# A change to a kernel

A Trainium2 kernel in raw Bass. Each change is traced through the code before it is run; then its result is given, and at the end why.

## The inputs

From the reference program:

~~~python
kernel_name = 'mk_conv_preact_d2_conv_nchw192_r2_73b36b'
_drawn_inputs = setup_inputs
def setup_inputs(seed: int=0):
    np.random.seed(seed)
    _w = jnp.asarray
    def _rec_inputs():
        import jax
        import jax.numpy as jnp
        _gk = jax.random.key(seed)
        x = -0.0001836 + 1 * jax.random.normal(jax.random.fold_in(_gk, 1), (4, 96, 128, 128), jnp.float32)
        return x
    x = _rec_inputs()
    def _L0_conv_setup():
        import jax, jax.numpy as jnp
        import numpy as np
        B, C, H, W = (8, 96, 128, 128)
        def _dwconv(x, w, pad):
            return jax.lax.conv_general_dilated(x, w, window_strides=(1, 1), padding=[(pad, pad), (pad, pad)], dimension_numbers=('NCHW', 'OIHW', 'NCHW'), feature_group_count=x.shape[1])
        key = jax.random.key(seed)
        k1, k2, k3, k4, k5 = jax.random.split(key, 5)
        x = jax.random.normal(k1, (B, C, H, W), dtype=jnp.float32)
        w1 = jax.random.normal(k2, (C, 1, 1, 1), dtype=jnp.float32) * 0.1
        w3 = jax.random.normal(k3, (C, 1, 3, 3), dtype=jnp.float32) * 0.1
        w5 = jax.random.normal(k4, (C, 1, 5, 5), dtype=jnp.float32) * 0.1
        alpha = jax.random.normal(k5, (4,), dtype=jnp.float32)
        return {'x': x, 'w1': w1, 'w3': w3, 'w5': w5, 'alpha': alpha}
    _L0_conv_all = _L0_conv_setup()
    _L0_conv_in = {k: v for k, v in _L0_conv_all.items() if k in ('w1', 'w3', 'w5', 'alpha')}
    del _L0_conv_all
    def _L1_conv_setup():
        import jax, jax.numpy as jnp
        import numpy as np
        from jax import lax
        key = jax.random.key(seed)
        k1, k2, k3 = jax.random.split(key, 3)
        B, C, H, W = (16, 96, 64, 64)
        x = jax.random.normal(k1, (B, C, H, W), dtype=jnp.float32)
        fan_in = 9.0
        bound = 1.0 / np.sqrt(fan_in)
        w = jax.random.uniform(k2, (1, 1, 3, 3), jnp.float32, -bound, bound)
        b = jax.random.uniform(k3, (1,), jnp.float32, -bound, bound)
        return {'x': x, 'w': w, 'b': b}
    _L1_conv_all = _L1_conv_setup()
    _L1_conv_in = {k: v for k, v in _L1_conv_all.items() if k in ('w', 'b')}
    del _L1_conv_all
    return {'x': x, 'L0_conv_w1': _L0_conv_in['w1'], 'L0_conv_w3': _L0_conv_in['w3'], 'L0_conv_w5': _L0_conv_in['w5'], 'L0_conv_alpha': _L0_conv_in['alpha'], 'L1_conv_w': _L1_conv_in['w'], 'L1_conv_b': _L1_conv_in['b']}
def setup_inputs(seed=0):
    import zlib
    import numpy as np
    out = dict(_drawn_inputs(seed))
    spreads = {}
    factors = {}
    for name, (base, spread) in spreads.items():
        noise = np.random.default_rng([zlib.crc32(name.encode()), seed]).standard_normal(out[name].shape)
        drawn = base * np.exp(spread * noise) if base else spread * noise
        out[name] = jnp.asarray(drawn.astype(out[name].dtype))
    for name, factor in factors.items():
        out[name] = (out[name] * factor).astype(out[name].dtype)
    return out
~~~

## The kernel

This version passes the check below. Parts that the changes do not touch are left out, as marked.

~~~python
import concourse.bass as bass
from concourse import mybir
from contextlib import ExitStack
def preact_conv_stack(nc: bass.Bass, x: bass.AP, w1: bass.AP, w3: bass.AP, w5: bass.AP, alpha: bass.AP,
                      w_b: bass.AP, b_b: bass.AP, out: bass.AP):
    fp32 = mybir.dt.float32
    fp16 = mybir.dt.float16
    bf16 = mybir.dt.bfloat16
    i32 = mybir.dt.int32
    ALU = mybir.AluOpType
    ACT = mybir.ActivationFunctionType
    AX = mybir.AxisListType
    NB, C, H, W = x.shape
    GROUPS = 32
    CG = C // GROUPS
    NU = GROUPS // 2
    P = H
    R = H // 2
    K5 = 5
    PAD = K5 // 2
    WP = W + 2 * PAD
    NM = 2 * K5
    TOEP = 2 * R - 1
    NK = C + 1
    GN_EPS = 1e-5
    SUB = CG * W
    ROW = NB * CG * WP
    EDGE = ROW - 2 * PAD
    HX, HY, HBIAS = 60, 18, 32
    HROWS = (HX, HBIAS + 3)
    FAR = (2, 1)
    TAPS = (range(K5), range(1, K5 - 1))
    NX = 6
    NF = 4
    G_SCALE = 256.0
    W_SCALE = 2.0 ** 14
    ONE = 2.0 ** 15
    X, Y = 0, 1
    LO, HI = slice(0, R), slice(R, P)
    HALVES = (LO, HI)
    ctx = ExitStack()
    with ctx:
        def sb(name, shape, dt=fp32):
            return ctx.enter_context(nc.sbuf_tensor(name, shape, dt))
        def sem(name):
            return ctx.enter_context(nc.semaphore(name))
        diag_dram = nc.dram_tensor("diag_scratch", [NK, TOEP * NM], fp16, kind="Internal").ap()
        edge_dram = [nc.dram_tensor(f"edge_scratch{s}", [2, 2, 2, 2, FAR[s], ROW], fp16, kind="Internal").ap() for s in (X, Y)]
        tap_dram = [nc.dram_tensor(f"tap_scratch{s}", [2, 2, 2, 2 * FAR[s] * len(TAPS[s]), ROW], fp16, kind="Internal").ap()
# ... lines 50 to 75 left out
        halo_w = [sb("halo_wX", [P, NU * CG, 2, R], fp16), sb("halo_wY", [P, 2, R], fp16)]
        band3_raw = sb("band3_raw", [P, R * NM], fp16)
        band3 = sb("band3", [P, R * NM], fp16)
        band_raw = sb("band_raw", [P, 2, CG, R * NM], fp16)
        band5 = sb("band5", [P, 2, CG, R * NM], fp16)
        xt = sb("xt", [P, NX, NB, CG, 2, W])
        gn_f = [sb(f"gn_f{s}", [P, NF, CG, 2, W]) for s in "XY"]
        gn = [sb(f"gn{s}", [P, 2, 2, 2, NB, CG, WP], fp16) for s in "XY"]
        gn_hi = [t[:, :, 0, :, :, :, :] for t in gn]
        gn_lo = [t[:, :, 1, :, :, :, :] for t in gn]
        halo = [sb(f"halo{s}", [P, 2, NB, CG, WP], fp16) for s in "XY"]
        stats = sb("stats", [P, 2, NB, 2, 6])
# ... lines 88 to 91 left out
        g_mul = sb("g_mul", [P, 2, 2 * NB])
        g_add = sb("g_add", [P, 2, 2 * NB])
        ps = ctx.enter_context(nc.psum_tensor("ps", [P, CG, 2, 4 * W], fp32))
        ps_s = ctx.enter_context(nc.psum_tensor("ps_s", [P, 4 * W], fp32))
        ps_t = ctx.enter_context(nc.psum_tensor("ps_t", [P, 4 * W], fp32))
# ... lines 97 to 102 left out
        ident_ready = sem("ident_ready")
        picks_zero = sem("picks_zero")
        halo_w_zero = sem("halo_w_zero")
        halo_zero = sem("halo_zero")
        k_step = sem("k_step")
        picks_ready = sem("picks_ready")
        halo_w_made = sem("halo_w_made")
        halo_w_ready = sem("halo_w_ready")
        k_first_out = sem("k_first_out")
        k_out = sem("k_out")
        const_ready = sem("const_ready")
        pads_zero = sem("pads_zero")
        flipped = sem("flipped")
        band3_in = sem("band3_in")
        flip3_done = sem("flip3_done")
        x_first_in = [sem(f"x_first_in{b}") for b in range(NB)]
        x_in = [sem(f"x_in{r}") for r in range(NX)]
        band_in = [sem(f"band_in{p}") for p in range(2)]
        stored = [sem(f"stored{r}") for r in range(NX)]
        edges_landed = [sem(f"edges_landed{s}") for s in "XY"]
        edges_spread_out = [sem(f"edges_spread_out{s}") for s in "XY"]
        halo_in = [[sem(f"halo_in{s}{p}") for p in range(2)] for s in "XY"]
        conv_done = [sem("conv1_done"), sem("conv2_done")]
        evac_done = [sem("evac1_done"), sem("evac2_done")]
        stats_done = sem("stats_done")
# ... lines 128 to 132 left out
        norm_step = sem("norm_step")
        affine_ready = sem("affine_ready")
        hi_done = [sem(f"hi_done{s}") for s in "XY"]
        lo_done = [sem(f"lo_done{s}") for s in "XY"]
        NORM_OPS = 9
        WARM_UP = 11
        LAST = NU - 1
        LAG = 2
        PERIODS = NU + LAG
        block = ctx.enter_context(nc.Block())
        def x_landed(n):
            return 128 * (n // NX + 1) - (128 if n % NX == 0 else 0)
        def halo_landed(n):
            return 64 * (n // 2 + 1)
        def edges_out(eng, s, i):
            p = i % 2
            pitch = gn[s][0:1, 0, 0, 0, 0, 0, :].ap[0][0]
            eng.wait_ge(lo_done[s], NB * (i + 1))
            eng.wait_ge(hi_done[s], NB * (i + 1))
            for side in range(2):
                if s == X:
                    for g in range(2):
                        row = R * g + (0, R - 2)[side]
                        src = gn[s][row:row + 2, p, :, 1 - side, :, :, :].rearrange("r h b c w -> r h (b c w)")
                        eng.dma_start(edge_dram[s][p, g, :, side, :, :].rearrange("h r e -> r h e"), src).then_inc(edges_landed[s], 16)
                else:
                    row = (0, R - 1)[side]
                    src = gn[s][row:row + 1, p, :, 1 - side, :, :, :]
                    eng.dma_start(edge_dram[s][p, :, :, side, 0, :],
                                  bass.AP(src.tensor, src.offset, [[R * pitch, 2], [2 * ROW, 2], [1, ROW]]))\
                       .then_inc(edges_landed[s], 16)
        def edges_spread(eng, s, i):
            p = i % 2
            taps = TAPS[s]
            eng.wait_ge(edges_landed[s], (64, 32)[s] * (i + 1))
            src = edge_dram[s][p, 0, 0, 0, 0:1, :]
            dst = tap_dram[s][p, 0, 0, 0:1, :]
            rows = 8 * FAR[s]
            eng.dma_start(bass.AP(dst.tensor, dst.offset, [[len(taps) * ROW, rows], [ROW, len(taps)], [1, EDGE]]),
                          bass.AP(src.tensor, src.offset + taps[0], [[ROW, rows], [1, len(taps)], [1, EDGE]]))\
               .then_inc(edges_spread_out[s], 16)
        def edges_in(eng, s, i):
            p = i % 2
            n = 2 * FAR[s] * len(TAPS[s])
            eng.wait_ge(edges_spread_out[s], 16 * (i + 1))
            if i >= 2:
                eng.wait_ge(conv_done[s], 4 * CG * (i - 1))
            for g in range(2):
                eng.dma_start(halo[s][R * g:R * g + 2 * n, p, :, :, :].rearrange("r b c w -> r (b c w)")[:, 0:EDGE],
                              tap_dram[s][p, g, :, :, 0:EDGE].rearrange("h r e -> (h r) e")).then_inc(halo_in[s][p], 16)
                eng.dma_start(halo[s][R * g + 2 * n:R * g + 3 * n, p, :, :, :].rearrange("r b c w -> r (b c w)")[:, 0:EDGE],
                              tap_dram[s][p, g, 0, :, 0:EDGE]).then_inc(halo_in[s][p], 16)
        def load_x(eng, n, b, done):
            for g in range(2):
                c = 2 * CG * n + CG * g
                eng.dma_start(xt[HALVES[g], n % NX, b, :, :, :].rearrange("p c e w -> p (c e) w"),
                              x[b, c:c + CG, :, :].rearrange("c (e p) w -> p (c e) w", e=2)).then_inc(done, 16)
        def store(eng, n, b):
            for g in range(2):
                c = 2 * CG * n + CG * g
                eng.dma_start(out[b, c:c + CG, :, :].rearrange("c (e p) w -> p (c e) w", e=2),
                              xt[HALVES[g], n % NX, b, :, :, :].rearrange("p c e w -> p (c e) w"))\
                   .then_inc(stored[n % NX], 16)
        @block.sync
        def _(sp):
            with nc.allow_non_contiguous_dma(reason="a few small weights"):
                sp.dma_start(k_w1[0:C, :], w1.rearrange("c a h w -> c (a h w)")).then_inc(k_in, 16)
                sp.dma_start(k_w5[0:C, :, :], w5.rearrange("c a h w -> c (a h) w")).then_inc(k_in, 16)
                sp.dma_start(k_w3[C:NK, :, :], w_b.rearrange("c a h w -> c (a h) w")).then_inc(k_in, 16)
                sp.dma_start(k_b[C:NK, :], b_b.rearrange("(a n) -> a n", a=1)).then_inc(k_in, 16)
            def load_band(k):
                for g in range(2):
                    rows = diag_dram[2 * CG * k + CG * g:2 * CG * k + CG * g + 1, :]
                    sp.dma_start(band_raw[HALVES[g], k % 2, :, :],
                                 bass.AP(rows.tensor, rows.offset, [[NM, R], [TOEP * NM, CG], [1, R * NM]]))\
                      .then_inc(band_in[k % 2], 16)
# ... lines 209 to 215 left out
            for rows in HALVES:
                sp.dma_start(band3_raw[rows, :], bass.AP(shared.tensor, shared.offset, [[NM, R], [1, R * NM]]))\
                  .then_inc(band3_in, 16)
            load_band(1)
            for b in range(NB):
                load_x(sp, 2, b, x_in[2])
            edges_out(sp, X, 0)
            edges_spread(sp, X, 0)
            edges_in(sp, X, 0)
            sp.wait_ge(halo_zero, 3)
            for j in range(PERIODS):
                if j >= 3:
                    sp.wait_ge(evac_done[Y], CG * (j - 2))
                    for b in range(NB):
                        store(sp, j - 3, b)
                if 2 <= j:
                    edges_out(sp, Y, j - 2)
                if j + 2 < NU:
                    sp.wait_ge(flipped, j + 1)
                    load_band(j + 2)
                if 2 <= j:
                    edges_spread(sp, Y, j - 2)
                if j + 3 < NU:
                    if j >= 3:
                        sp.wait_ge(stored[(j - 3) % NX], 128 * ((j - 3) // NX + 1))
                    for b in range(NB):
                        load_x(sp, j + 3, b, x_in[(j + 3) % NX])
                if 2 <= j:
                    edges_in(sp, Y, j - 2)
                if j + 1 < NU:
                    edges_out(sp, X, j + 1)
                    edges_spread(sp, X, j + 1)
                    edges_in(sp, X, j + 1)
            for n in range(PERIODS - 3, NU):
                sp.wait_ge(evac_done[Y], CG * (n + 1))
                for b in range(NB):
                    store(sp, n, b)
            for r in range(NX):
                sp.wait_ge(stored[r], 128 * ((LAST - r) // NX + 1))
        @block.tensor
        def _(pe):
# ... lines 257 to 264 left out
            def conv(s, i, c):
                p = i % 2
                taps = TAPS[s]
                parts = [(t, m, gn_hi[s]) for t in taps for m in (t, K5 + t)] + [(t, t, gn_lo[s]) for t in taps]
                if c == 0:
                    pe.wait_ge(hi_done[s], NB * (i + 1))
                    if s == X:
                        pe.wait_ge(flipped, i + 1)
                    elif i == 0:
                        pe.wait_ge(flip3_done, 1)
                if s == X and i >= 3:
                    pe.wait_ge(evac_done[Y], CG * (i - 3) + c + 1)
                elif s == X and i >= 1:
                    pe.wait_ge(evac_done[X], CG * (i - 1) + c + 1)
                elif s == Y:
                    pe.wait_ge(evac_done[X], CG * min(i + LAG, LAST) + c + 1)
                    if i + LAG > LAST:
                        pe.wait_ge(evac_done[Y], CG * (i - 1) + c + 1)
                for n, (t, m, src) in enumerate(parts):
                    if c == 0 and src is gn_lo[s] and t == taps[0]:
                        pe.wait_ge(lo_done[s], NB * (i + 1))
                    def band(rows, half):
                        return band5[rows, p, c, m::NM] if s == X else band3[rows, m::NM]
                    tiles(s, c, band, lambda rows, half: src[rows, p, half, :, c, t:t + W], n == 0, False)
            def edge(s, i, c):
                if c == 0:
                    pe.wait_ge(halo_in[s][i % 2], halo_landed(i))
                def used(rows):
                    return slice(rows.start, rows.start + HROWS[s])
                tiles(s, c, lambda rows, half: halo_w[s][used(rows), CG * i + c, half, :] if s == X else halo_w[s][used(rows), half, :],
                      lambda rows, half: halo[s][used(rows), i % 2, :, c, 0:W], False, True)
            def mean_product(n):
                if n > 0:
                    pe.wait_ge(var_read, n)
                pe.wait_ge(stats_done, n + 1)
                for rows in HALVES:
                    nc.tensor.matmul(ps_s[rows, 0:8 * NB], ones_mean[rows, :],
                                     stats[rows, :, :, :, :].rearrange("h s b e (d t) -> h (s b e d) t", d=2)[:, :, 1],
                                     start=True, stop=True).then_inc(mean_done, 1)
            def var_product(n):
                pe.wait_ge(dev_done, n + 1)
                for rows in HALVES:
                    nc.tensor.matmul(ps_s[rows, 0:24 * NB], ones_var[rows, :],
                                     stats[rows, :, :, :, :].rearrange("h s b e t -> h (s b e t)"),
                                     start=True, stop=True).then_inc(var_done, 1)
            def halo_weights():
                pe.wait_ge(ident_ready, 3)
                pe.wait_ge(picks_ready, 9)
                for g, rows in enumerate(HALVES):
                    def of_half(t):
                        return t[:, 0:C].rearrange("k (a g c) -> k a g c", g=2, c=CG)[:, :, g, :]
                    for q in range(4):
                        nc.tensor.matmul(ps[rows, 2, 1, 64 * q:64 * q + NU * CG], pick_x[:, q, :], of_half(ident),
                                         start=True, stop=True)
                    for q in range(3):
                        nc.tensor.matmul(ps[rows, 2, 1, 256 + 4 * q:257 + 4 * q], pick_y[:, q, :], ident[:, C:NK],
                                         start=True, stop=True)
                    nc.tensor.matmul(ps[rows, 2, 1, 320:320 + NU * CG], k_unscale[:, :], of_half(identb),
                                     start=True, stop=True)
                    nc.tensor.matmul(ps[rows, 2, 1, 320 + NU * CG:321 + NU * CG], k_unscale[:, :], identb[:, C:NK],
                                     start=True, stop=True).then_inc(halo_w_made, 1)
            pe.wait_ge(const_ready, 3)
            for _ in range(WARM_UP):
                nc.tensor.matmul(ps[LO, 2, 0, 0:R], ones_mean[LO, :], ones_mean[LO, :], start=True, stop=True)
            halo_weights()
            mean_product(0)
            var_product(0)
            pe.wait_ge(pads_zero, 8)
            def whole(s, i, c):
                conv(s, i, c)
                edge(s, i, c)
            for i in range(PERIODS):
                if i == 0:
                    for c in range(CG):
                        if c == 2:
                            pe.wait_ge(halo_w_ready, 9)
                        conv(X, i, c)
                    for c in range(CG):
                        edge(X, i, c)
                elif i < NU:
                    for c in range(CG):
                        whole(X, i, c)
                if i < LAG:
                    mean_product(i + 1)
                    var_product(i + 1)
                else:
                    whole(Y, i - LAG, 0)
                    whole(Y, i - LAG, 1)
                    if i < NU:
                        mean_product(i + 1)
                    whole(Y, i - LAG, 2)
                    if i < NU:
                        var_product(i + 1)
        @block.scalar
        def _(act):
            with nc.allow_non_contiguous_dma(reason="a few small weights"):
                act.dma_start(k_w3[0:C, :, :], w3.rearrange("c a h w -> c (a h) w")).then_inc(k_in, 16)
                act.dma_start(k_alpha[0:C, :], alpha.rearrange("(a n) -> a n", a=1).to_broadcast([C, 4])).then_inc(k_in, 16)
            for b in range(NB):
                load_x(act, 0, b, x_first_in[b])
            for b in range(NB):
                load_x(act, 1, b, x_in[1])
            act.wait_ge(const_ready, 3)
            nc.scalar.activation(warm[:, :], eps_t[:, :], ACT.Sqrt)
            def root(n):
                act.wait_ge(norm_step, NORM_OPS * n + 4)
                nc.scalar.activation(std[:, :], var[:, :], ACT.Sqrt, bias=eps_t[:, 0:1]).then_inc(std_done, 1)
            def normalize(s, i, n, at):
                act.wait_ge(affine_ready, n + 1)
                if i == 0:
                    act.wait_ge(pads_zero, 8)
                if i >= 2:
                    act.wait_ge(conv_done[s], 4 * CG * (i - 1))
                for b in range(NB):
                    k = NB * i + b
                    by = dict(bias=g_add[:, n % 2, at + b:at + b + 1], scale=g_mul[:, n % 2, at + b:at + b + 1])
                    src = xt[:, i % NX, b, :, :, :]
                    if k >= NF:
                        act.wait_ge(lo_done[s], k - NF + 1)
                    nc.scalar.activation(gn_f[s][:, k % NF, :, :, :], src, ACT.Identity, **by)
                    nc.scalar.activation(gn_hi[s][:, i % 2, :, b, :, PAD:PAD + W].rearrange("p e c w -> p c e w"), src,
                                         ACT.Identity, **by).then_inc(hi_done[s], 1)
            def halo_weights():
                act.wait_ge(halo_w_made, 2)
                act.wait_ge(halo_w_zero, 1)
                nc.scalar.copy(unscale[:, :], ps[:, 2, 1, 320:321 + NU * CG]).then_inc(halo_w_ready, 1)
                made = ps[:, 2, 1, 0:256].rearrange("p (q n) -> p n q", q=4)
                for q in range(4):
                    nc.scalar.copy(halo_w[X][:, :, (1, 1, 0, 0)[q], (0, 1, R - 2, R - 1)[q]], made[:, 0:NU * CG, q])\
                      .then_inc(halo_w_ready, 1)
                for q, half, at in ((0, 1, slice(0, 1)), (2, 1, slice(1, R)), (1, 0, slice(R - 1, R)), (2, 0, slice(0, R - 1))):
                    nc.scalar.copy(halo_w[Y][:, half, at], ps[:, 2, 1, 256 + 4 * q:257 + 4 * q].to_broadcast([P, at.stop - at.start]))\
                      .then_inc(halo_w_ready, 1)
            root(0)
            normalize(X, 0, 0, 0)
            halo_weights()
            normalize(X, 1, 0, NB)
            for j in range(1, NU + 1):
                root(j)
                if j + 1 < NU:
                    normalize(X, j + 1, j, 0)
                normalize(Y, j - 1, j, NB)
        @block.vector
        def _(dve):
            for t in (k_w1[C:NK, :], k_w5[C:NK, :, :], k_alpha[C:NK, 0:2], k_alpha[C:NK, 3:4], k_b[0:C, :]):
                nc.vector.memset(t, 0.0).then_inc(k_rest, 1)
            nc.vector.memset(k_alpha[C:NK, 2:3], 1.0).then_inc(k_rest, 1)
            nc.vector.memset(ones_mean[:, :], 1.0 / (4 * R)).then_inc(const_ready, 1)
            nc.vector.memset(ones_var[:, :], 1.0 / (4 * R * SUB // 2)).then_inc(const_ready, 1)
            nc.vector.memset(eps_t[:, :], GN_EPS).then_inc(const_ready, 1)
            for s in (X, Y):
                for p in range(2):
                    for at in (0, PAD + W):
                        nc.vector.memset(gn[s][:, p, :, :, :, :, at:at + PAD].rearrange("h k e b c w -> h (k e b c) w"), 0.0)\
                          .then_inc(pads_zero, 1)
            nc.vector.memset(pick_x[:, :, :], 0.0).then_inc(picks_zero, 1)
            nc.vector.memset(pick_y[:, :, :], 0.0).then_inc(picks_zero, 1)
            def stats_of(at, i, b):
                flat = xt[:, i % NX, b, :, :, :].rearrange("p c e w -> p (c e w)")
                for e in range(2):
                    st = nc.vector.bn_stats(stats[:, at, b, e, :], flat[:, SUB * e:SUB * (e + 1)])
                return st
            halves = stats[:, :, :, :, :].rearrange("h s b e (d t) -> h (s b) (e d) t", d=2)[:, :, :, 1]
            def deviations(n):
                dve.wait_ge(mean_done, 2 * (n + 1))
                nc.vector.tensor_reduce(mean, ps_s[:, 0:8 * NB].rearrange("h (b e) -> h b e", e=4),
                                        AX.X, ALU.add).then_inc(norm_step, 1)
                dve.wait_ge(norm_step, NORM_OPS * n + 1)
                by_sub = dev.rearrange("h (b e) -> h b e", e=4)
                mean_of = mean.unsqueeze(2).to_broadcast([P, 2 * NB, 4])
                nc.vector.tensor_tensor(by_sub, halves, mean_of, ALU.subtract).then_inc(norm_step, 1)
                dve.wait_ge(norm_step, NORM_OPS * n + 2)
                nc.vector.tensor_tensor(halves, halves, mean_of, ALU.subtract).then_inc(norm_step, 1)
                dve.wait_ge(norm_step, NORM_OPS * n + 3)
                nc.vector.scalar_tensor_tensor(out=halves, in0=by_sub, scalar=float(SUB // 2), in1=halves,
                                               op0=ALU.mult, op1=ALU.mult).then_inc(dev_done, 1)
            def affine(n):
                dve.wait_ge(var_done, 2 * (n + 1))
                sums = ps_s[:, 0:24 * NB].rearrange("h (b e t) -> h b e t", e=4, t=3)[:, :, :, 1:3]
                nc.vector.tensor_reduce(var[:, :], sums, AX.XY, ALU.add).then_inc(norm_step, 1)
                dve.wait_ge(norm_step, NORM_OPS * n + 4)
                nc.vector.tensor_scalar(var_eps[:, :], var[:, :], GN_EPS, None, ALU.add).then_inc(var_read, 1)
                dve.wait_ge(std_done, n + 1)
                nc.vector.reciprocal(r0, std[:, :]).then_inc(norm_step, 1)
                dve.wait_ge(norm_step, NORM_OPS * n + 5)
                dve.wait_ge(var_read, n + 1)
                nc.vector.tensor_tensor(newton[:, :], r0, var_eps[:, :], ALU.mult).then_inc(norm_step, 1)
                dve.wait_ge(norm_step, NORM_OPS * n + 6)
                nc.vector.tensor_tensor(newton[:, :], r0, newton[:, :], ALU.mult).then_inc(norm_step, 1)
                dve.wait_ge(norm_step, NORM_OPS * n + 7)
                nc.vector.tensor_scalar(newton[:, :], newton[:, :], -0.5 * G_SCALE, 1.5 * G_SCALE, ALU.mult, ALU.add)\
                  .then_inc(norm_step, 1)
                dve.wait_ge(norm_step, NORM_OPS * n + 8)
                if n >= 2:
                    dve.wait_ge(hi_done[X], NB * min(n, NU))
                if n >= 3:
                    dve.wait_ge(hi_done[Y], NB * (n - 2))
                nc.vector.tensor_tensor(g_mul[:, n % 2, :], r0, newton[:, :], ALU.mult).then_inc(norm_step, 1)
                dve.wait_ge(norm_step, NORM_OPS * n + 9)
                nc.vector.scalar_tensor_tensor(out=g_add[:, n % 2, :], in0=mean, scalar=-1.0, in1=g_mul[:, n % 2, :],
                                               op0=ALU.mult, op1=ALU.mult).then_inc(affine_ready, 1)
            def in_order(dst, src, n):
                return nc.vector.tensor_copy(dst.bitcast(i32).rearrange("h (c o m) -> h c o m", c=n, m=NM // 2),
                                             src.bitcast(i32).rearrange("h (c o m) -> h c o m", c=n, m=NM // 2)[:, :, ::-1, :])
            def flip(k):
                dve.wait_ge(band_in[k % 2], 32 * (k // 2 + 1))
                if k > 1:
                    dve.wait_ge(conv_done[X], 4 * CG * (k - 1))
                in_order(band5[:, k % 2, :, :].rearrange("h c o -> h (c o)"),
                         band_raw[:, k % 2, :, :].rearrange("h c o -> h (c o)"), CG).then_inc(flipped, 1)
            def evacuate(s, i, c):
                dve.wait_ge(conv_done[s], 4 * CG * i + 4 * (c + 1))
                at = CG * i + c if s == X else NU * CG
                r = i % NX
                for rows, half in ((slice(0, P), 0), (LO, 1), (HI, 1)):
                    frm = rows if half == 0 else (HI if rows == LO else LO)
                    here = xt[rows, r, :, c, half, :]
                    ev = nc.vector.scalar_tensor_tensor(
                        out=here, in0=ps[frm, c, half, :].rearrange("h (b w) -> h b w", b=NB),
                        scalar=unscale[rows, at:at + 1], in1=here, op0=ALU.mult, op1=ALU.add)
                ev.then_inc(evac_done[s], 1)
            def x_stats(i, b):
                if i == 0:
                    dve.wait_ge(x_first_in[b], 32)
                elif b == 0:
                    dve.wait_ge(x_in[i % NX], x_landed(i))
                return stats_of(Y if i == 1 else X, i, b)
            def y_stats(i):
                dve.wait_ge(evac_done[X], CG * (i + 1))
                for b in range(NB):
                    st = stats_of(Y, i, b)
                st.then_inc(stats_done, 1)
            dve.wait_ge(k_in, 96)
            dve.wait_ge(k_rest, 6)
            nc.vector.tensor_scalar(kern[:, :, :], k_w5[:, :, :], k_alpha[:, 3:4], None, ALU.mult).then_inc(k_step, 1)
            nc.vector.scalar_tensor_tensor(out=k_mid[:, :], in0=k_w1[:, :], scalar=k_alpha[:, 1:2], in1=k_alpha[:, 0:1],
                                           op0=ALU.mult, op1=ALU.add).then_inc(k_step, 1)
            nc.vector.scalar_tensor_tensor(out=k_abs[:, :], in0=k_b[:, :], scalar=-1.0, in1=k_b[:, :],
                                           op0=ALU.mult, op1=ALU.max).then_inc(k_step, 1)
            dve.wait_ge(k_step, 3)
            nc.vector.scalar_tensor_tensor(out=kern[:, 1:4, 1:4], in0=k_w3[:, :, :], scalar=k_alpha[:, 2:3],
# ... lines 506 to 533 left out
            dve.wait_ge(k_step, 13)
            nc.vector.tensor_tensor(mid[:, :, K5:NM], kern[:, :, :], mid[:, :, 0:K5], ALU.subtract).then_inc(k_step, 1)
            x_stats(0, 2)
            x_stats(0, 3)
            dve.wait_ge(picks_zero, 2)
            dve.wait_ge(k_step, 14)
            pick_rows = pick_x[:, :, 0:HX].rearrange("k q (u s j t) -> k q u s j t", u=3, s=2, t=K5)
# ... lines 541 to 559 left out
            dve.wait_ge(k_step, 17)
            nc.vector.tensor_copy(pick_y[:, 2, HBIAS + 1:HBIAS + 2], k_rest2[:, 1:2]).then_inc(k_step, 1)
            dve.wait_ge(k_step, 18)
            nc.vector.tensor_tensor(pick_y[:, 2, HBIAS + 2:HBIAS + 3], k_rest2[:, 1:2],
                                    pick_y[:, 2, HBIAS + 1:HBIAS + 2], ALU.subtract).then_inc(k_step, 1)
            dve.wait_ge(k_step, 19)
            for q in range(2):
                nc.vector.tensor_copy(pick_y[:, q, HBIAS:HBIAS + 3], pick_y[:, 2, HBIAS:HBIAS + 3]).then_inc(picks_ready, 1)
            nc.vector.tensor_scalar(k_unscale[:, :], k_pow[:, 0:1].to_broadcast([NK, R]), 1.0 / (W_SCALE * G_SCALE), None,
                                    ALU.mult).then_inc(picks_ready, 1)
            for b in range(NB):
                st = x_stats(1, b)
            st.then_inc(stats_done, 1)
            deviations(0)
            affine(0)
            flip(0)
            for b in range(NB):
                dve.wait_ge(hi_done[X], b + 1)
                nc.vector.tensor_tensor(gn_lo[X][:, 0, :, b, :, PAD:PAD + W].rearrange("p e c w -> p c e w"),
                                        gn_f[X][:, b, :, :, :],
                                        gn_hi[X][:, 0, :, b, :, PAD:PAD + W].rearrange("p e c w -> p c e w"),
                                        ALU.subtract).then_inc(lo_done[X], 1)
            dve.wait_ge(band3_in, 32)
            in_order(band3[:, :], band3_raw[:, :], 1).then_inc(flip3_done, 1)
            for i in range(PERIODS):
                if 1 <= i <= NU:
                    affine(i)
                if i + 1 < NU:
                    flip(i + 1)
                if i + 2 < NU:
                    x_stats(i + 2, 0)
                    x_stats(i + 2, 1)
                if i < NU:
                    if i == 0:
                        dve.wait_ge(halo_w_ready, 1)
                    evacuate(X, i, 0)
                if i + 2 < NU:
# ... lines 597 to 602 left out
                if i >= LAG:
                    evacuate(Y, i - LAG, 0)
                    if i < NU:
                        deviations(i + 1)
                    evacuate(Y, i - LAG, 1)
                    evacuate(Y, i - LAG, 2)
                elif i < NU:
                    deviations(i + 1)
        @block.gpsimd
        def _(pool):
            nc.gpsimd.memset(diag[:, :, :], 0.0).then_inc(diag_zero, 1)
            nc.gpsimd.memset(ident[:, :], 0.0).then_inc(ident_ready, 1)
            pool.wait_ge(ident_ready, 1)
            nc.gpsimd.affine_select(out=ident[:, :], in_=ident[:, :], pattern=[[-1, NK]], compare_op=ALU.not_equal,
                                    fill=1.0, base=0, channel_multiplier=1).then_inc(ident_ready, 1)
            pool.wait_ge(ident_ready, 2)
            nc.gpsimd.tensor_copy(identb[:, :], ident[:, :]).then_inc(ident_ready, 1)
            nc.gpsimd.memset(halo_w[X][:, :, :, :], 0.0).then_inc(halo_w_zero, 1)
            nc.gpsimd.memset(halo[Y][:, :, :, :, :], 0.0).then_inc(halo_zero, 1)
            pool.wait_ge(halo_zero, 1)
            for rows in HALVES:
                ones = slice(rows.start + HBIAS, rows.start + HBIAS + 3)
                nc.gpsimd.memset(halo[Y][ones, :, :, :, :], ONE).then_inc(halo_zero, 1)
            def low_part(s, i):
                if i >= 2:
                    pool.wait_ge(conv_done[s], 4 * CG * (i - 1))
                for b in range(NB):
                    k = NB * i + b
                    pool.wait_ge(hi_done[s], k + 1)
                    nc.gpsimd.tensor_tensor(gn_lo[s][:, i % 2, :, b, :, PAD:PAD + W].rearrange("p e c w -> p c e w"),
                                            gn_f[s][:, k % NF, :, :, :],
                                            gn_hi[s][:, i % 2, :, b, :, PAD:PAD + W].rearrange("p e c w -> p c e w"),
                                            ALU.subtract).then_inc(lo_done[s], 1)
            pool.wait_ge(pads_zero, 8)
            pool.wait_ge(halo_zero, 3)
            pool.wait_ge(lo_done[X], NB)
            low_part(X, 1)
            for j in range(1, NU + 1):
                if j + 1 < NU:
                    low_part(X, j + 1)
                low_part(Y, j - 1)
_INS = ["x", "L0_conv_w1", "L0_conv_w3", "L0_conv_w5", "L0_conv_alpha", "L1_conv_w", "L1_conv_b"]
def kernel(**inputs):
    import numpy as _np
# ... lines 647 to 651 left out
    for name in _INS:
        a = _np.ascontiguousarray(inputs[name])
        arrays[f"in_{name}_dram"] = a
        args.append(nc.dram_tensor(f"in_{name}_dram", a.shape, _mybir.dt.from_np(a.dtype), kind="ExternalInput").ap())
    args.append(nc.dram_tensor("out_0_dram", inputs["x"].shape, _mybir.dt.float32, kind="ExternalOutput").ap())
# ... lines 657 to 660 left out
~~~

## The check

Each version is built for the chip and then run in the instruction-level simulator with its race detector on. The run must end, and the outputs must be finite and agree with the reference within bounds. A version can fail by a data race, a semaphore race, a deadlock, NaN or inf, wrong values, a read of memory that it has not written, or a refusal by the build. The simulator fills memory that was never written with NaN and refuses most reads of bytes that still belong to an earlier tile.

## Change 1, to the kernel above

~~~diff
--- before.py
+++ after.py
@@ -103,7 +103,7 @@
         ident_ready = sem("ident_ready")
         picks_zero = sem("picks_zero")
         halo_w_zero = sem("halo_w_zero")
-        halo_zero = sem("halo_zero")
+        halo_ones = sem("halo_ones")
         k_step = sem("k_step")
         picks_ready = sem("picks_ready")
         halo_w_made = sem("halo_w_made")
@@ -133,6 +133,8 @@
         norm_step = sem("norm_step")
         affine_ready = sem("affine_ready")
         hi_done = [sem(f"hi_done{s}") for s in "XY"]
+        f_done = [sem(f"f_done{s}") for s in "XY"]
+        lo_split_done = [sem(f"lo_split_done{s}") for s in "XY"]
         lo_done = [sem(f"lo_done{s}") for s in "XY"]
         NORM_OPS = 9
         WARM_UP = 11
@@ -144,10 +146,14 @@
             return 128 * (n // NX + 1) - (128 if n % NX == 0 else 0)
         def halo_landed(n):
             return 64 * (n // 2 + 1)
+        def split(s, i):
+            return (s, i) in ((X, 0), (Y, LAST))
         def edges_out(eng, s, i):
             p = i % 2
             pitch = gn[s][0:1, 0, 0, 0, 0, 0, :].ap[0][0]
             eng.wait_ge(lo_done[s], NB * (i + 1))
+            if split(s, i):
+                eng.wait_ge(lo_split_done[s], 2)
             eng.wait_ge(hi_done[s], NB * (i + 1))
             for side in range(2):
                 if s == X:
@@ -200,6 +206,8 @@
                 sp.dma_start(k_w5[0:C, :, :], w5.rearrange("c a h w -> c (a h) w")).then_inc(k_in, 16)
                 sp.dma_start(k_w3[C:NK, :, :], w_b.rearrange("c a h w -> c (a h) w")).then_inc(k_in, 16)
                 sp.dma_start(k_b[C:NK, :], b_b.rearrange("(a n) -> a n", a=1)).then_inc(k_in, 16)
+            for b in range(2, NB):
+                load_x(sp, 0, b, x_first_in[b])
             def load_band(k):
                 for g in range(2):
                     rows = diag_dram[2 * CG * k + CG * g:2 * CG * k + CG * g + 1, :]
@@ -222,34 +230,45 @@
             edges_out(sp, X, 0)
             edges_spread(sp, X, 0)
             edges_in(sp, X, 0)
-            sp.wait_ge(halo_zero, 3)
+            sp.wait_ge(halo_ones, 1)
+            def store_part(n, batches):
+                if n >= 0:
+                    sp.wait_ge(evac_done[Y], CG * (n + 1))
+                    for b in batches:
+                        store(sp, n, b)
+            def load_part(n, batches):
+                if 3 <= n < NU:
+                    if n >= NX:
+                        sp.wait_ge(stored[n % NX], 128 * (n // NX))
+                    for b in batches:
+                        load_x(sp, n, b, x_in[n % NX])
             for j in range(PERIODS):
-                if j >= 3:
-                    sp.wait_ge(evac_done[Y], CG * (j - 2))
-                    for b in range(NB):
-                        store(sp, j - 3, b)
-                if 2 <= j:
-                    edges_out(sp, Y, j - 2)
+                y = j - LAG
+                if y >= 0:
+                    edges_out(sp, Y, y)
+                if j < NU:
+                    store_part(j - 3, (0, 1))
+                if y >= 0:
+                    edges_spread(sp, Y, y)
+                if j < NU:
+                    store_part(j - 3, (2, 3))
+                if y >= 0:
+                    edges_in(sp, Y, y)
+                if j >= NU:
+                    store_part(j - 3, range(NB))
                 if j + 2 < NU:
                     sp.wait_ge(flipped, j + 1)
                     load_band(j + 2)
-                if 2 <= j:
-                    edges_spread(sp, Y, j - 2)
-                if j + 3 < NU:
-                    if j >= 3:
-                        sp.wait_ge(stored[(j - 3) % NX], 128 * ((j - 3) // NX + 1))
-                    for b in range(NB):
-                        load_x(sp, j + 3, b, x_in[(j + 3) % NX])
-                if 2 <= j:
-                    edges_in(sp, Y, j - 2)
+                load_part(j + 3, (0, 1))
                 if j + 1 < NU:
                     edges_out(sp, X, j + 1)
+                load_part(j + 3, (2,))
+                if j + 1 < NU:
                     edges_spread(sp, X, j + 1)
+                load_part(j + 3, (3,))
+                if j + 1 < NU:
                     edges_in(sp, X, j + 1)
-            for n in range(PERIODS - 3, NU):
-                sp.wait_ge(evac_done[Y], CG * (n + 1))
-                for b in range(NB):
-                    store(sp, n, b)
+            store_part(LAST, range(NB))
             for r in range(NX):
                 sp.wait_ge(stored[r], 128 * ((LAST - r) // NX + 1))
         @block.tensor
@@ -283,6 +302,8 @@
                 for n, (t, m, src) in enumerate(parts):
                     if c == 0 and src is gn_lo[s] and t == taps[0]:
                         pe.wait_ge(lo_done[s], NB * (i + 1))
+                        if split(s, i):
+                            pe.wait_ge(lo_split_done[s], 2)
                     def band(rows, half):
                         return band5[rows, p, c, m::NM] if s == X else band3[rows, m::NM]
                     tiles(s, c, band, lambda rows, half: src[rows, p, half, :, c, t:t + W], n == 0, False)
@@ -326,7 +347,6 @@
             pe.wait_ge(const_ready, 3)
             for _ in range(WARM_UP):
                 nc.tensor.matmul(ps[LO, 2, 0, 0:R], ones_mean[LO, :], ones_mean[LO, :], start=True, stop=True)
-            halo_weights()
             mean_product(0)
             var_product(0)
             pe.wait_ge(pads_zero, 8)
@@ -335,32 +355,38 @@
                 edge(s, i, c)
             for i in range(PERIODS):
                 if i == 0:
-                    for c in range(CG):
-                        if c == 2:
-                            pe.wait_ge(halo_w_ready, 9)
-                        conv(X, i, c)
+                    conv(X, i, 0)
+                    halo_weights()
+                    conv(X, i, 1)
+                    mean_product(1)
+                    pe.wait_ge(halo_w_ready, 9)
+                    conv(X, i, 2)
+                    var_product(1)
                     for c in range(CG):
                         edge(X, i, c)
                 elif i < NU:
                     for c in range(CG):
                         whole(X, i, c)
                 if i < LAG:
-                    mean_product(i + 1)
-                    var_product(i + 1)
+                    mean_product(i + 2)
+                    var_product(i + 2)
                 else:
-                    whole(Y, i - LAG, 0)
-                    whole(Y, i - LAG, 1)
+                    conv(Y, i - LAG, 0)
+                    conv(Y, i - LAG, 1)
+                    edge(Y, i - LAG, 0)
                     if i < NU:
-                        mean_product(i + 1)
-                    whole(Y, i - LAG, 2)
+                        mean_product(i + 2)
+                    conv(Y, i - LAG, 2)
+                    edge(Y, i - LAG, 1)
                     if i < NU:
-                        var_product(i + 1)
+                        var_product(i + 2)
+                    edge(Y, i - LAG, 2)
         @block.scalar
         def _(act):
             with nc.allow_non_contiguous_dma(reason="a few small weights"):
                 act.dma_start(k_w3[0:C, :, :], w3.rearrange("c a h w -> c (a h) w")).then_inc(k_in, 16)
                 act.dma_start(k_alpha[0:C, :], alpha.rearrange("(a n) -> a n", a=1).to_broadcast([C, 4])).then_inc(k_in, 16)
-            for b in range(NB):
+            for b in range(2):
                 load_x(act, 0, b, x_first_in[b])
             for b in range(NB):
                 load_x(act, 1, b, x_in[1])
@@ -369,7 +395,7 @@
             def root(n):
                 act.wait_ge(norm_step, NORM_OPS * n + 4)
                 nc.scalar.activation(std[:, :], var[:, :], ACT.Sqrt, bias=eps_t[:, 0:1]).then_inc(std_done, 1)
-            def normalize(s, i, n, at):
+            def normalize(s, i, n, at, both=True):
                 act.wait_ge(affine_ready, n + 1)
                 if i == 0:
                     act.wait_ge(pads_zero, 8)
@@ -379,9 +405,12 @@
                     k = NB * i + b
                     by = dict(bias=g_add[:, n % 2, at + b:at + b + 1], scale=g_mul[:, n % 2, at + b:at + b + 1])
                     src = xt[:, i % NX, b, :, :, :]
-                    if k >= NF:
-                        act.wait_ge(lo_done[s], k - NF + 1)
-                    nc.scalar.activation(gn_f[s][:, k % NF, :, :, :], src, ACT.Identity, **by)
+                    if both:
+                        if k >= NF:
+                            act.wait_ge(lo_done[s], k - NF + 1)
+                        if s == X and i == 1 and b == 0:
+                            act.wait_ge(lo_split_done[X], 2)
+                        nc.scalar.activation(gn_f[s][:, k % NF, :, :, :], src, ACT.Identity, **by)
                     nc.scalar.activation(gn_hi[s][:, i % 2, :, b, :, PAD:PAD + W].rearrange("p e c w -> p c e w"), src,
                                          ACT.Identity, **by).then_inc(hi_done[s], 1)
             def halo_weights():
@@ -396,14 +425,15 @@
                     nc.scalar.copy(halo_w[Y][:, half, at], ps[:, 2, 1, 256 + 4 * q:257 + 4 * q].to_broadcast([P, at.stop - at.start]))\
                       .then_inc(halo_w_ready, 1)
             root(0)
-            normalize(X, 0, 0, 0)
+            normalize(X, 0, 0, 0, False)
             halo_weights()
-            normalize(X, 1, 0, NB)
+            root(1)
+            normalize(X, 1, 1, 0)
             for j in range(1, NU + 1):
-                root(j)
+                root(j + 1)
                 if j + 1 < NU:
-                    normalize(X, j + 1, j, 0)
-                normalize(Y, j - 1, j, NB)
+                    normalize(X, j + 1, j + 1, 0)
+                normalize(Y, j - 1, j + 1, NB, j < NU)
         @block.vector
         def _(dve):
             for t in (k_w1[C:NK, :], k_w5[C:NK, :, :], k_alpha[C:NK, 0:2], k_alpha[C:NK, 3:4], k_b[0:C, :]):
@@ -417,9 +447,13 @@
                     for at in (0, PAD + W):
                         nc.vector.memset(gn[s][:, p, :, :, :, :, at:at + PAD].rearrange("h k e b c w -> h (k e b c) w"), 0.0)\
                           .then_inc(pads_zero, 1)
+            nc.vector.memset(halo_w[X][:, :, :, :], 0.0).then_inc(halo_w_zero, 1)
+            nc.vector.memset(stats[:, :, :, :, :], 0.0).then_inc(const_ready, 1)
             nc.vector.memset(pick_x[:, :, :], 0.0).then_inc(picks_zero, 1)
             nc.vector.memset(pick_y[:, :, :], 0.0).then_inc(picks_zero, 1)
             def stats_of(at, i, b):
+                if i == 0 and b == 0 and at == X:
+                    dve.wait_ge(const_ready, 4)
                 flat = xt[:, i % NX, b, :, :, :].rearrange("p c e w -> p (c e w)")
                 for e in range(2):
                     st = nc.vector.bn_stats(stats[:, at, b, e, :], flat[:, SUB * e:SUB * (e + 1)])
@@ -456,9 +490,9 @@
                   .then_inc(norm_step, 1)
                 dve.wait_ge(norm_step, NORM_OPS * n + 8)
                 if n >= 2:
-                    dve.wait_ge(hi_done[X], NB * min(n, NU))
-                if n >= 3:
-                    dve.wait_ge(hi_done[Y], NB * (n - 2))
+                    dve.wait_ge(hi_done[X], NB * min(n - 1, NU))
+                if n >= 4:
+                    dve.wait_ge(hi_done[Y], NB * (n - 3))
                 nc.vector.tensor_tensor(g_mul[:, n % 2, :], r0, newton[:, :], ALU.mult).then_inc(norm_step, 1)
                 dve.wait_ge(norm_step, NORM_OPS * n + 9)
                 nc.vector.scalar_tensor_tensor(out=g_add[:, n % 2, :], in0=mean, scalar=-1.0, in1=g_mul[:, n % 2, :],
@@ -483,12 +517,29 @@
                         out=here, in0=ps[frm, c, half, :].rearrange("h (b w) -> h b w", b=NB),
                         scalar=unscale[rows, at:at + 1], in1=here, op0=ALU.mult, op1=ALU.add)
                 ev.then_inc(evac_done[s], 1)
+            def whole_part(s, i, n, at):
+                dve.wait_ge(affine_ready, n + 1)
+                for b in range(NB):
+                    k = NB * i + b
+                    if k >= NF:
+                        dve.wait_ge(lo_done[s], k - NF + 1)
+                    nc.vector.tensor_scalar(gn_f[s][:, k % NF, :, :, :], xt[:, i % NX, b, :, :, :],
+                                            g_mul[:, n % 2, at + b:at + b + 1], g_add[:, n % 2, at + b:at + b + 1],
+                                            ALU.mult, ALU.add).then_inc(f_done[s], 1)
+            def low_split(s, i):
+                for b in (1, 3):
+                    dve.wait_ge(hi_done[s], NB * i + b + 1)
+                    dve.wait_ge(f_done[s], b + 1)
+                    nc.vector.tensor_tensor(gn_lo[s][:, i % 2, :, b, :, PAD:PAD + W].rearrange("p e c w -> p c e w"),
+                                            gn_f[s][:, (NB * i + b) % NF, :, :, :],
+                                            gn_hi[s][:, i % 2, :, b, :, PAD:PAD + W].rearrange("p e c w -> p c e w"),
+                                            ALU.subtract).then_inc(lo_split_done[s], 1)
             def x_stats(i, b):
                 if i == 0:
                     dve.wait_ge(x_first_in[b], 32)
                 elif b == 0:
                     dve.wait_ge(x_in[i % NX], x_landed(i))
-                return stats_of(Y if i == 1 else X, i, b)
+                return stats_of(X, i, b)
             def y_stats(i):
                 dve.wait_ge(evac_done[X], CG * (i + 1))
                 for b in range(NB):
@@ -534,7 +585,12 @@
             dve.wait_ge(k_step, 13)
             nc.vector.tensor_tensor(mid[:, :, K5:NM], kern[:, :, :], mid[:, :, 0:K5], ALU.subtract).then_inc(k_step, 1)
             x_stats(0, 2)
-            x_stats(0, 3)
+            x_stats(0, 3).then_inc(stats_done, 1)
+            deviations(0)
+            flip(0)
+            affine(0)
+            whole_part(X, 0, 0, 0)
+            low_split(X, 0)
             dve.wait_ge(picks_zero, 2)
             dve.wait_ge(k_step, 14)
             pick_rows = pick_x[:, :, 0:HX].rearrange("k q (u s j t) -> k q u s j t", u=3, s=2, t=K5)
@@ -567,23 +623,19 @@
                 nc.vector.tensor_copy(pick_y[:, q, HBIAS:HBIAS + 3], pick_y[:, 2, HBIAS:HBIAS + 3]).then_inc(picks_ready, 1)
             nc.vector.tensor_scalar(k_unscale[:, :], k_pow[:, 0:1].to_broadcast([NK, R]), 1.0 / (W_SCALE * G_SCALE), None,
                                     ALU.mult).then_inc(picks_ready, 1)
+            dve.wait_ge(band3_in, 32)
+            in_order(band3[:, :], band3_raw[:, :], 1).then_inc(flip3_done, 1)
             for b in range(NB):
                 st = x_stats(1, b)
             st.then_inc(stats_done, 1)
-            deviations(0)
-            affine(0)
-            flip(0)
-            for b in range(NB):
-                dve.wait_ge(hi_done[X], b + 1)
-                nc.vector.tensor_tensor(gn_lo[X][:, 0, :, b, :, PAD:PAD + W].rearrange("p e c w -> p c e w"),
-                                        gn_f[X][:, b, :, :, :],
-                                        gn_hi[X][:, 0, :, b, :, PAD:PAD + W].rearrange("p e c w -> p c e w"),
-                                        ALU.subtract).then_inc(lo_done[X], 1)
-            dve.wait_ge(band3_in, 32)
-            in_order(band3[:, :], band3_raw[:, :], 1).then_inc(flip3_done, 1)
+            deviations(1)
+            affine(1)
             for i in range(PERIODS):
                 if 1 <= i <= NU:
-                    affine(i)
+                    affine(i + 1)
+                if i == NU:
+                    whole_part(Y, LAST, NU + 1, NB)
+                    low_split(Y, LAST)
                 if i + 1 < NU:
                     flip(i + 1)
                 if i + 2 < NU:
@@ -603,26 +655,30 @@
                 if i >= LAG:
                     evacuate(Y, i - LAG, 0)
                     if i < NU:
-                        deviations(i + 1)
+                        deviations(i + 2)
                     evacuate(Y, i - LAG, 1)
                     evacuate(Y, i - LAG, 2)
                 elif i < NU:
-                    deviations(i + 1)
+                    deviations(i + 2)
         @block.gpsimd
         def _(pool):
             nc.gpsimd.memset(diag[:, :, :], 0.0).then_inc(diag_zero, 1)
+            nc.gpsimd.memset(halo[Y][:, :, :, :, :], ONE).then_inc(halo_ones, 1)
             nc.gpsimd.memset(ident[:, :], 0.0).then_inc(ident_ready, 1)
             pool.wait_ge(ident_ready, 1)
             nc.gpsimd.affine_select(out=ident[:, :], in_=ident[:, :], pattern=[[-1, NK]], compare_op=ALU.not_equal,
                                     fill=1.0, base=0, channel_multiplier=1).then_inc(ident_ready, 1)
             pool.wait_ge(ident_ready, 2)
             nc.gpsimd.tensor_copy(identb[:, :], ident[:, :]).then_inc(ident_ready, 1)
-            nc.gpsimd.memset(halo_w[X][:, :, :, :], 0.0).then_inc(halo_w_zero, 1)
-            nc.gpsimd.memset(halo[Y][:, :, :, :, :], 0.0).then_inc(halo_zero, 1)
-            pool.wait_ge(halo_zero, 1)
-            for rows in HALVES:
-                ones = slice(rows.start + HBIAS, rows.start + HBIAS + 3)
-                nc.gpsimd.memset(halo[Y][ones, :, :, :, :], ONE).then_inc(halo_zero, 1)
+            def low_split(s, i):
+                pool.wait_ge(pads_zero, 8)
+                for b in (0, 2):
+                    pool.wait_ge(hi_done[s], NB * i + b + 1)
+                    pool.wait_ge(f_done[s], b + 1)
+                    nc.gpsimd.tensor_tensor(gn_lo[s][:, i % 2, :, b, :, PAD:PAD + W].rearrange("p e c w -> p c e w"),
+                                            gn_f[s][:, (NB * i + b) % NF, :, :, :],
+                                            gn_hi[s][:, i % 2, :, b, :, PAD:PAD + W].rearrange("p e c w -> p c e w"),
+                                            ALU.subtract).then_inc(lo_done[s], 2)
             def low_part(s, i):
                 if i >= 2:
                     pool.wait_ge(conv_done[s], 4 * CG * (i - 1))
@@ -633,14 +689,14 @@
                                             gn_f[s][:, k % NF, :, :, :],
                                             gn_hi[s][:, i % 2, :, b, :, PAD:PAD + W].rearrange("p e c w -> p c e w"),
                                             ALU.subtract).then_inc(lo_done[s], 1)
-            pool.wait_ge(pads_zero, 8)
-            pool.wait_ge(halo_zero, 3)
-            pool.wait_ge(lo_done[X], NB)
+            low_split(X, 0)
             low_part(X, 1)
             for j in range(1, NU + 1):
                 if j + 1 < NU:
                     low_part(X, j + 1)
-                low_part(Y, j - 1)
+                if j < NU:
+                    low_part(Y, j - 1)
+            low_split(Y, LAST)
 _INS = ["x", "L0_conv_w1", "L0_conv_w3", "L0_conv_w5", "L0_conv_alpha", "L1_conv_w", "L1_conv_b"]
 def kernel(**inputs):
     import numpy as _np
~~~

### Trace

1. Hunks in order.
- `halo_zero` becomes `halo_ones`; `f_done` and `lo_split_done` are new.
- `split` names (X,0) and (Y,LAST); `edges_out` and `conv` gain `lo_split_done >= 2`.
- SP loads batches 2 and 3 of x0; stores and loads are cut into parts around the edge DMAs.
- PE moves `halo_weights`, shifts `mean_product`/`var_product` by one, and runs `conv(Y,·,1)` before `edge(Y,·,0)`.
- ACT drops `gn_f` for the two split units; X i uses statistics n=i and Y i uses n=i+2.
- DVE gains memsets of `halo_w[X]` and `stats`, plus `whole_part` and `low_split`; the `g_mul` guards change.
- Pool fills all of `halo[Y]` with ONE, and gains its own `low_split`.

2. Statistics numbering (NU=16). `stats_done` is raised after x0 (1), after x1 (2), then by `y_stats(i)` to i+3, i=0..15, ending at 18. `mean_product` runs n=0, 1, then i+2 up to 17, waiting n+1, at most 18. `deviations` runs 0, 1, 2..17; `affine` 0, 1, then i+1 for i=1..16, so 2..17; `root` 0, 1, 2..17. `norm_step` still gets nine increments per n: three in deviations, six in affine. The counts agree.

3. Does round 0 read the unset Y half of `stats`? `memset(stats, 0.0)` raises `const_ready` to 4, and `stats_of` waits 4 at (0,0). Later batches follow on the in-order DVE queue, and PE gets there through `stats_done`. Y zeros give mean 0 and variance 0; the root is of 1e-5, so no division by zero occurs. Deviations leave those Y halves at zero for round 1. The waits of 3 on `const_ready` concern the first three DVE memsets, and all its increments come from DVE in order. The first `x_stats(0,·)` calls lie in lines left out.

4. Overwriting `stats` or `ps_s` too early? `x_stats(1)` follows `affine(0)`, which waited `var_done >= 2`. In loop i, `affine(i+1)` waits `var_done >= 2(i+2)` before `x_stats(i+2)`; at i=0 `affine(1)` already ran. `mean_product(n)` waits `var_read >= n`, raised after the reduce from `ps_s`; `var_product` waits `dev_done`, which follows the mean reduce. No overlap remains.

5. Overwriting `g_mul[n%2]`: the earlier readers are X n-2 and Y n-4. The waits are `hi_done[X] >= NB*min(n-1,NU)` and `hi_done[Y] >= NB*(n-3)`. At n=2: X0, 4. At n=4: X2 is 12 and Y0 is 4. At n=17: X15 is 64 and Y13 is 56. These are exact. The DVE reader `whole_part(X,0)` is earlier on the same queue and is followed by a `low_split` wait on its `f_done`.

6. Split low part, X0. DVE writes slots 0..3 of `gn_f[X]` with `f_done` 1..4. Pool subtracts b=0 and 2, adding 2 each to `lo_done`, total 4; DVE subtracts 1 and 3, `lo_split_done` 2. Both wait on `hi_done`. ACT for X1 needs `lo_done >= 1`, which only b=0 meets (value 2), and `lo_split_done >= 2` for slots 1 and 3; b=2 asks for 3, met only at 4. Every slot is protected. From X1 on, `lo_done` starts at 4 and counts one each.

7. Split Y15. `low_part(Y,·)` runs 0..14, so `lo_done[Y]` is 60. `whole_part(Y,15,17,NB)` has k=60..63 and waits 57..60. `f_done[Y]` starts at zero, matching `b + 1`; slots are k%4=b. Pool's `low_split` lacks the `conv_done` wait of `low_part`: can it overwrite `gn_lo[Y]` half 1 while conv(Y,13) reads? It waits `hi_done[Y] >= 61`, and ACT raised that only after `act.wait_ge(conv_done[s], 4 * CG * (i - 1))` = 168, conv(Y,13) complete with its edges. DVE's part waits the same semaphore. The order is transitive and holds.

8. `whole_part` operands: fp32 SBUF tensors and two fp32 `[P,1]` scalars, all from partition 0, legal for `tensor_scalar`. Its two roundings differ from ACT's fused result at fp32 level only. xt of Y15 was evacuated by DVE before `y_stats(15)` waited on it.

9. `halo[Y]` all ONE. Rows 0:18 get DMA data in the first EDGE columns; the last four columns belong to the final pad, while `edge` reads `0:W`. Rows 18:32 hold 32768 instead of 0, but `pick_y` is zeroed there and only the bias columns are visibly filled, so the weights are zero and the products finite. The left-out tap lines presumably fill 0:18. SP waits `halo_ones >= 1` before any Y DMA, and PE inherits that through `halo_in`. The old `pool.wait_ge(halo_zero, 3)` guarded nothing that Pool reads.

10. `halo_w[X]` memset on DVE: ACT still waits `halo_w_zero`. `halo_weights` writes bank `ps[:,2,1]` after conv(X,0,0), in another bank; ACT reads it while conv(X,0,1) uses c=1; conv(X,0,2) waits `halo_w_ready >= 9`. No bank meeting.

11. Startup deadlock? DVE: x0 statistics, `deviations(0)`, `flip(0)`, `affine(0)`, `whole_part`, `low_split`, picks, the `band3` flip, x1 statistics, `deviations(1)`, `affine(1)`. `flip(0)` needs band 0; step 14 of `k_step`, issued just before, appears to complete the weights it is built from (the deciding SP lines are left out). PE conv(X,0,0) needs items already past; `halo_weights` needs picks; `mean_product(1)` needs x1 statistics; `var_product(1)` needs `deviations(1)`. ACT serves `halo_weights` before `root(1)`. No backward wait.

12. Middle and last periods. PE: conv0, conv1, edge0, mean, conv2, edge1, var, edge2. DVE: evacuate 0, deviations, evacuate 1, 2. Evacuate 0 needs only edge0; deviations need mean; var needs deviations. At i=15, n=17 works. At i=16, DVE's `low_split(Y,15)` needs hi of Y15, which needs conv(Y,13), finished in PE's i=15 without later DVE work. Then Y14 and Y15 evacuate. conv1 before edge0 uses separate banks; the body of `tiles` is left out, though X0 already used that interleaving.

13. SP. j=3: edges Y1, store 0, then `load_part(6)` waits `stored[0] >= 128`, all eight store DMAs. j=12 loads 15 after store 9, waiting 256. j=16 and 17 store 13 and 14, then LAST. Store(j-3) needs evacuations from DVE's i=j-1, whose Y halo was issued at SP j-1. Loads of j+3 after `edges_out(X,j+1)` need normalize X j+1, based on `affine(j+1)` at DVE i=j, which precedes `x_stats(j+3)` at i=j+1. No cycle.

14. The riskiest new access is `low_split(Y,LAST)` without its own `conv_done` wait, closed by ACT's `act.wait_ge(conv_done[s], 4 * CG * (i - 1))` ahead of `hi_done`. No fault was found; the left-out lines for SP startup and `tiles` keep some doubt. The forecast is that the check should be met.

Verdict before the run: it passes the check (chance of passing: 87 in 100).

### Result

The version passed the check.

## Why change 1 passed

A near version failed with a data race:

~~~text
RaceCondition: Serialization hazard (Pool instruction with Q7 core 2 writing SBUF partitions 32-47 then Pool instruction with Q7 core 0 writing SBUF partitions 32-47): the earlier instruction is Pool instruction #11 and engine Pool is only synchronized with Pool instructions through #8 when the current instruction issues; two Q7 cores both reading, or both writing, the same 16 SBUF partitions at the same time can corrupt data and hang the Pool engine (seen on trn2 hardware). Make the Pool engine wait for the earlier instruction's completion before it issues the current one.
Earlier instruction:
[cut]
~~~

From that version to this one:

~~~diff
--- before.py
+++ after.py
@@ -104,5 +104,5 @@
         picks_zero = sem("picks_zero")
         halo_w_zero = sem("halo_w_zero")
-        halo_zero = sem("halo_zero")
+        halo_ones = sem("halo_ones")
         k_step = sem("k_step")
         picks_ready = sem("picks_ready")
@@ -231,5 +231,5 @@
             edges_spread(sp, X, 0)
             edges_in(sp, X, 0)
-            sp.wait_ge(halo_zero, 3)
+            sp.wait_ge(halo_ones, 1)
             def store_part(n, batches):
                 if n >= 0:
@@ -449,5 +449,4 @@
                           .then_inc(pads_zero, 1)
             nc.vector.memset(halo_w[X][:, :, :, :], 0.0).then_inc(halo_w_zero, 1)
-            nc.vector.memset(halo[Y][:, :, :, :, :], 0.0).then_inc(halo_zero, 1)
             nc.vector.memset(stats[:, :, :, :, :], 0.0).then_inc(const_ready, 1)
             nc.vector.memset(pick_x[:, :, :], 0.0).then_inc(picks_zero, 1)
@@ -665,4 +664,5 @@
         def _(pool):
             nc.gpsimd.memset(diag[:, :, :], 0.0).then_inc(diag_zero, 1)
+            nc.gpsimd.memset(halo[Y][:, :, :, :, :], ONE).then_inc(halo_ones, 1)
             nc.gpsimd.memset(ident[:, :], 0.0).then_inc(ident_ready, 1)
             pool.wait_ge(ident_ready, 1)
@@ -691,9 +691,4 @@
                                             ALU.subtract).then_inc(lo_done[s], 1)
             low_split(X, 0)
-            pool.wait_ge(halo_zero, 1)
-            for rows in HALVES:
-                ones = slice(rows.start + HBIAS, rows.start + HBIAS + 3)
-                nc.gpsimd.memset(halo[Y][ones, :, :, :, :], ONE).then_inc(halo_zero, 1)
-            pool.wait_ge(halo_zero, 3)
             low_part(X, 1)
             for j in range(1, NU + 1):
~~~

The easiest place to break was Pool's fill of `halo[Y]`. Pool's Q7 cores count from the operand's start partition.

In the near version, `nc.gpsimd.memset(halo[Y][ones, :, :, :, :], ONE)` starts at partition 32 in the first half, so core 0 writes partitions 32-47's block. `low_split(X, 0)` ran just before it on all 128 partitions, where that block belongs to core 2. The message reports this collision: core 2 writing, then core 0, with Pool synchronized only through #8 while the earlier instruction is #11. That #11 is a `low_split` subtraction is likely, since the operands are cut. `pool.wait_ge(halo_zero, 1)` waited on a DVE memset and so ordered nothing on Pool.

This version fills everything with `nc.gpsimd.memset(halo[Y][:, :, :, :, :], ONE)`, starting at partition 0. The printed Pool tiles all use their full first dimension, so each block keeps one core, and the removed waits are not needed for that.

The original kernel also had the partial memsets, but `pool.wait_ge(halo_zero, 1)` there waited for Pool's own full memset, and `pool.wait_ge(halo_zero, 3)` held back `low_part`.

The rule is the message's. The Trainium skill's GPSIMD page adds that consecutive Pool instructions are no barrier between cores. Chip behaviour: not run.

The trace in hindsight. Step 9 came closest to the deciding point and missed it. Its "guarded nothing that Pool reads" holds for reads, but the old wait also kept core 0's partial memsets apart from later full-width Pool writes. The trace never asked which core owns partitions 32-47, and step 14 put the main risk at `low_split(Y, LAST)`. The recounted values stand: 18 for `stats_done`, 60 for `lo_done[Y]`, 168 for `conv_done[Y]`, 256 for `stored[3]`. Step 11 rested on left-out SP lines, step 12 on `tiles`, and step 9 presumed tap rows. In the simulator the pass settles those doubts: no deadlock, and values within bounds with the ONE fill.

To carry over. When a Pool instruction with a nonzero start partition is moved, or a wait beside it is removed, work out which Q7 core reads or writes each 16-partition block in its Pool neighbours, and check that a wait on Pool's own completion or an explicit drain separates differing cores that both read, or both write, a block.
